# A change to a kernel

A Trainium2 kernel in Tile for eight cores. Each change is traced through the code before it is run; then its result is given, and at the end why.

## The inputs

From the reference program:

~~~python
kernel_name = 'mk_perceiver_d1_seqx_r4_0a1b65'
~~~

The reference program's inputs, by name, type and shape, before any split over the cores:

~~~text
x: bfloat16 [8, 64, 256]
ctx_1024: bfloat16 [8, 1601, 256]
L0_xattn_Wq: bfloat16 [256, 256]
L0_xattn_Wk: bfloat16 [256, 256]
L0_xattn_Wv: bfloat16 [256, 256]
L0_xattn_gru_wih: bfloat16 [768, 256]
L0_xattn_gru_whh: bfloat16 [768, 256]
L0_xattn_gru_bih: bfloat16 [768]
L0_xattn_gru_bhh: bfloat16 [768]
L0_xattn_slot_norm_w: bfloat16 [256]
L0_xattn_input_norm_w: bfloat16 [256]
L0_attn_Wq: bfloat16 [256, 1024]
L0_attn_Wkv: bfloat16 [256, 2048]
L0_attn_Wout: bfloat16 [1024, 256]
L0_attn_b_out: bfloat16 [256]
L0_attn_pos_emb: bfloat16 [64, 64]
L0_ffn_gate_w: bfloat16 [256, 8]
L0_ffn_gate_up_w: bfloat16 [8, 256, 1024]
L0_ffn_down_w: bfloat16 [8, 512, 256]
~~~

## The kernel

This version passes the check below.

~~~python
from concourse import mybir
dt = mybir.dt
F32, BF16, I16 = dt.float32, dt.bfloat16, dt.int16
A = mybir.AluOpType
AF = mybir.ActivationFunctionType
AX = mybir.AxisListType
NLE = "natural_log_exp_and_others"
def input_shard_spec():
    ax = ("core_a", "core_b", "hbm")
    return {"x": (ax, None, None), "ctx_1024": (ax, None, None)}
class Ordered:
    def __init__(self, tc, eng):
        self._tc, self._eng = tc, eng
    def __getattr__(self, name):
        f = getattr(self._eng, name)
        tc = self._tc
        def call(*a, **k):
            r = f(*a, **k)
            tc.keep_in_program_order(r)
            return r
        return call
def kernel(tc, ins, outs):
    nc = tc.nc
    out = outs[0]
    ins = {k: v[tuple(slice(None) for _ in v.shape)] for k, v in ins.items()}
    V, S, G, T, Q = (Ordered(tc, e) for e in (nc.vector, nc.scalar, nc.gpsimd, nc.tensor, nc.sync))
    NT = 13
    GR = [(0, 4), (4, 9), (9, 13)]
    def mm(o, l, r, start, stop):
        T.matmul(o, l, r, start=start, stop=stop, skip_group_check=True)
    with tc.sbuf_pool(name="sb", bufs=1) as sp, tc.psum_pool(name="ps", bufs=1) as pp:
        def sb(shape, d, name):
            return sp.tile(shape, d, name=name)
        cnt = [0]
        def ps(bank, shape, d=F32):
            cnt[0] += 1
            return pp.tile(shape, d, tag="b%d" % bank, name="ps%d" % cnt[0])
        xs = sb([64, 256], BF16, "xs")
        P = sb([128, NT, 256], BF16, "P")
        ctx = ins["ctx_1024"]
        cm = ctx[0, 0:1536, :].rearrange("(t p) d -> p t d", p=128)
        Q.dma_start(out=P[:, 0:4, :], in_=cm[:, 0:4, :])
        S.dma_start(out=xs[:], in_=ins["x"][0, :, :])
        Q.dma_start(out=P[:, 7:10, :], in_=cm[:, 7:10, :])
        S.dma_start(out=P[:, 4:7, :], in_=cm[:, 4:7, :])
        S.preload_act_table_set(NLE)
        ones = sb([128, 128], BF16, "ones")
        V.memset(ones[:], 1.0)
        V.memset(P[:, 12, :], 0.0)
        Q.dma_start(out=P[:, 10:12, :], in_=cm[:, 10:12, :])
        Q.dma_start(out=P[0:65, 12, :], in_=ctx[0, 1536:1601, :])
        def loadw(name, shape, src, eng=None):
            t = sb(shape, BF16, name)
            (eng or Q).dma_start(out=t[:], in_=src)
            return t
        def warm(bank, n, dep=None):
            pd_ = ps(bank, [128, 512])
            for i in range(n):
                if dep is None:
                    mm(pd_[:], ones[:], ones[:].unsqueeze(1).to_broadcast([128, 4, 128]), True, True)
                else:
                    mm(pd_[:, 0:256], ones[:], dep, True, True)
        Wq = loadw("Wq", [128, 2, 256], ins["L0_xattn_Wq"].rearrange("(c p) e -> p c e", p=128))
        Wk = loadw("Wk", [128, 2, 256], ins["L0_xattn_Wk"].rearrange("(c p) e -> p c e", p=128))
        whT = sb([128, 2, 768], BF16, "whT")
        wiT = sb([128, 2, 768], BF16, "wiT")
        for c in range(2):
            Q.dma_start_transpose(out=wiT[:, c, :], in_=ins["L0_xattn_gru_wih"][:, c * 128:(c + 1) * 128])
        Wv = loadw("Wv", [128, 2, 256], ins["L0_xattn_Wv"].rearrange("(c p) e -> p c e", p=128))
        for c in range(2):
            Q.dma_start_transpose(out=whT[:, c, :], in_=ins["L0_xattn_gru_whh"][:, c * 128:(c + 1) * 128])
        idf = sb([128, 128], F32, "idf")
        G.memset(idf[:], 0.0)
        G.affine_select(out=idf[:], in_=idf[:], compare_op=A.not_equal, fill=1.0, base=0, pattern=[[-1, 128]], channel_multiplier=1)
        idb = sb([128, 128], BF16, "idb")
        G.tensor_copy(idb[:], idf[:])
        slr = loadw("slr", [1, 256], ins["L0_xattn_slot_norm_w"].unsqueeze(0), G)
        inr = loadw("inr", [1, 256], ins["L0_xattn_input_norm_w"].unsqueeze(0), G)
        onef = sb([1, 128], F32, "onef")
        V.memset(onef[:], 1.0)
        epsf = sb([1, 64], F32, "epsf")
        V.memset(epsf[:], 1e-6)
        o256 = sb([128, 128], BF16, "o256")
        V.memset(o256[:], 1.0 / 256)
        negI = sb([128, 128], BF16, "negI")
        V.tensor_scalar(negI[:], idf[:], -1.0, None, A.mult)
        bihr = loadw("bihr", [1, 768], ins["L0_xattn_gru_bih"].unsqueeze(0), G)
        bhhr = loadw("bhhr", [1, 768], ins["L0_xattn_gru_bhh"].unsqueeze(0), G)
        ssq = sb([128, NT], F32, "ssq")
        rsP = sb([128, NT], F32, "rsP")
        Pn = sb([128, NT, 256], BF16, "Pn")
        PT = sb([128, 2, NT * 128], BF16, "PT")
        scr = sb([128, NT, 256], BF16, "scr")
        def stat(t, eng):
            if eng is S:
                S.activation(scr[:, t, :], P[:, t, :], AF.Square, accum_out=ssq[:, t:t + 1])
            else:
                V.scalar_tensor_tensor(scr[:, t, :], P[:, t, :], 1.0, P[:, t, :], A.mult, A.mult, accum_out=ssq[:, t:t + 1])
        def rstd(g):
            g0, g1 = GR[g]
            S.activation(rsP[:, g0:g1], ssq[:, g0:g1], AF.Ln, bias=1e-6, scale=1.0 / 256)
            S.activation(rsP[:, g0:g1], rsP[:, g0:g1], AF.Exp, scale=-0.5)
        def norm(t, eng=None):
            (eng or V).tensor_scalar(Pn[:, t, :], P[:, t, :], rsP[:, t:t + 1], None, A.mult)
        def tr(dst, g, c):
            g0, g1 = GR[g]
            for t in range(g0, g1):
                T.transpose(dst[:, (t - g0) * 128:(t - g0 + 1) * 128], Pn[:, t, c * 128:(c + 1) * 128], idb[:])
        def ptv(g, src):
            g0, g1 = GR[g]
            V.tensor_scalar(PT[:, 0, g0 * 128:g1 * 128], src[0], cols[:, 2:3], None, A.mult)
            S.activation(PT[:, 1, g0 * 128:g1 * 128], src[1], AF.Copy, scale=cols[:, 3:4])
        def qproj(pq, src):
            for d in range(2):
                for e in range(2):
                    mm(pq[:, d, :], Am[:, e, d * 128:(d + 1) * 128], src[:, e, :], e == 0, e == 1)
        st = sb([64, 6], F32, "st")
        mv = sb([64, 2], F32, "mv")
        rs0 = sb([64, 1], F32, "rs0")
        ms0 = sb([64, 1], F32, "ms0")
        rs1 = sb([64, 1], F32, "rs1")
        x0 = sb([64, 256], F32, "x0")
        snb = sb([64, 256], BF16, "snb")
        cols = sb([128, 4], F32, "cols")
        xT = sb([128, 2, 64], F32, "xT")
        h = sb([128, 2, 64], F32, "h0")
        hb = sb([128, 2, 64], BF16, "hb0")
        sn = sb([128, 2, 64], BF16, "sn")
        Am = sb([128, 2, 256], BF16, "Am")
        wcT = sb([128, 2, 768], BF16, "wcT")
        qT = sb([128, 2, 64], BF16, "qT0")
        warm(0, 9)
        stat(1, S)
        stat(0, V)
        V.bn_stats(st[:], xs[:])
        V.bn_aggr(mv[:], st[:])
        S.activation(rs0[:], mv[:, 1:2], AF.Ln, bias=1e-5)
        S.activation(rs0[:], rs0[:], AF.Exp, scale=-0.5)
        stat(2, V)
        stat(3, S)
        V.tensor_scalar(ms0[:], mv[:, 1:2], rs0[:, 0:1], rs0[:, 0:1], A.mult, A.mult)
        pcol = ps(2, [128, 4])
        for c in range(2):
            mm(pcol[:, c:c + 1], slr[0:1, c * 128:(c + 1) * 128], ones[0:1, 0:1], c == 0, True)
        for c in range(2):
            mm(pcol[:, 2 + c:3 + c], inr[0:1, c * 128:(c + 1) * 128], ones[0:1, 0:1], False, True)
        pxt = ps(0, [128, 4, 64], BF16)
        for c in range(2):
            T.transpose(pxt[:, 2 + c, :], xs[:, c * 128:(c + 1) * 128], idb[0:64, 0:64])
        rstd(0)
        S.activation(rs1[:], ms0[:], AF.Ln, bias=1e-6)
        S.activation(rs1[:], rs1[:], AF.Exp, scale=-0.5)
        stat(5, S)
        stat(7, S)
        stat(4, V)
        V.tensor_scalar(cols[:, 0:2], pcol[:, 0:2], 1.0 / 16, None, A.mult)
        V.tensor_copy(cols[:, 2:4], pcol[:, 2:4])
        norm(3, G)
        for t in range(3):
            norm(t)
        V.tensor_tensor(rs1[:], rs1[:], rs0[:], A.mult)
        V.tensor_scalar(snb[:], xs[:], mv[:, 0:1], rs1[:, 0:1], A.subtract, A.mult)
        stat(6, V)
        stat(8, V)
        rstd(1)
        pa = ps(6, [128, 2, 256])
        for e in range(2):
            for c in range(2):
                mm(pa[:, e, :], Wq[:, c, e * 128:(e + 1) * 128], Wk[:, c, :], c == 0, c == 1)
        V.tensor_scalar(Am[:, 0, :], pa[:, 0, :], cols[:, 0:1], None, A.mult)
        S.activation(Am[:, 1, :], pa[:, 1, :], AF.Copy, scale=cols[:, 1:2])
        ptg = ps(7, [128, 2, 512], BF16)
        tr(ptg[:, 0, :], 0, 0)
        for c in range(2):
            T.transpose(pxt[:, c, :], snb[:, c * 128:(c + 1) * 128], idb[0:64, 0:64])
        tr(ptg[:, 1, :], 0, 1)
        warm(1, 2)
        V.tensor_copy(sn[:], pxt[:, 0:2, :])
        pq0 = ps(3, [128, 2, 64])
        qproj(pq0, sn)
        warm(1, 2)
        ptv(0, (ptg[:, 0, :], ptg[:, 1, :]))
        norm(8, G)
        V.tensor_copy(qT[:], pq0[:])
        for t in range(4, 8):
            norm(t)
        stat(9, S)
        stat(11, S)
        stat(10, V)
        stat(12, V)
        rstd(2)
        p4, p5 = ps(4, [128, 640], BF16), ps(5, [128, 640], BF16)
        SB = (2, 3, 6)
        for it in range(3):
            if it == 1:
                GR[:] = [(0, 5), (5, 10), (10, 13)]
            ex = sb([128, NT, 64], BF16, "ex%d" % it)
            w = sb([128, NT, 64], BF16, "w%d" % it)
            mx = sb([128, NT], BF16, "mx%d" % it)
            sm = sb([128, NT], F32, "sm%d" % it)
            r2 = sb([128, NT, 2], BF16, "r2%d" % it)
            sc = {}
            def score(g):
                t0, t1 = GR[g]
                sc[g] = ps(SB[g], [128, t1 - t0, 64])
                for t in range(t0, t1):
                    for c in range(2):
                        mm(sc[g][:, t - t0, :], PT[:, c, t * 128:(t + 1) * 128], qT[:, c, :], t == t0 and c == 0, False)
            def smax(g):
                t0, t1 = GR[g]
                V.tensor_reduce(mx[:, t0:t1], sc[g][:], AX.X, A.max)
            def sneg(g):
                t0, t1 = GR[g]
                mm(sc[g][:], negI[:], mx[:, t0:t1].unsqueeze(2).to_broadcast([128, t1 - t0, 64]), False, True)
            def sexp(g):
                t0, t1 = GR[g]
                S.activation(ex[:, t0:t1, :], sc[g][:], AF.Exp)
            def ssum(g):
                t0, t1 = GR[g]
                V.tensor_reduce(sm[:, t0:t1], ex[:, t0:t1, :], AX.X, A.add)
            def srec(g):
                t0, t1 = GR[g]
                with nc.allow_low_precision(reason="softmax reciprocal feeds a bf16 product"):
                    V.reciprocal(r2[:, t0:t1, :], sm[:, t0:t1].unsqueeze(2).to_broadcast([128, t1 - t0, 2]))
            def smul(g, eng):
                t0, t1 = GR[g]
                eng.tensor_tensor(
                    w[:, t0:t1, :].rearrange("p t (a b) -> p t a b", b=2),
                    ex[:, t0:t1, :].rearrange("p t (a b) -> p t a b", b=2),
                    r2[:, t0:t1, :].unsqueeze(2).to_broadcast([128, t1 - t0, 32, 2]), A.mult)
            def hidden_gates():
                first = True
                for c in range(6):
                    if c < 4:
                        mm(g1[:, c, :], bihr[0:1, c * 128:(c + 1) * 128], ones[0:1, 0:64], first, False)
                        first = False
                    mm(g1[:, c, :], bhhr[0:1, c * 128:(c + 1) * 128], ones[0:1, 0:64], False, False)
                for c in range(2):
                    mm(g2[:, c, :], bihr[0:1, (4 + c) * 128:(5 + c) * 128], ones[0:1, 0:64], c == 0, False)
                for c in range(6):
                    for e in range(2):
                        mm(g1[:, c, :], whT[:, e, c * 128:(c + 1) * 128], hb[:, e, :], False, c == 5 and e == 1)
            if it == 0:
                score(0)
                norm(12, G)
                tr(p4, 1, 0)
                tr(p5, 1, 1)
                warm(1, 2)
                ptv(1, (p4[:], p5[:]))
                smax(0)
                sneg(0)
                for t in range(9, 12):
                    norm(t)
                G.tensor_scalar(x0[:], xs[:], mv[:, 0:1], rs0[:, 0:1], A.subtract, A.mult)
                score(1)
                sexp(0)
                ptg = ps(7, [128, 2, 512], BF16)
                tr(ptg[:, 0, :], 2, 0)
                tr(ptg[:, 1, :], 2, 1)
                smax(1)
                ptv(2, (ptg[:, 0, :], ptg[:, 1, :]))
                sneg(1)
                pw0, pw1 = ps(4, [128, 512]), ps(5, [128, 512])
                pw2 = ps(1, [128, 2, 256])
                for d in range(2):
                    for pw, o, n in (((pw0, pw1)[d], 0, 512), (pw2[:, d, :], 512, 256)):
                        for c in range(2):
                            mm(pw[:], Wv[:, c, d * 128:(d + 1) * 128], wiT[:, c, o:o + n], c == 0, c == 1)
                score(2)
                ph0 = ps(7, [128, 2, 64])
                for c in range(2):
                    T.transpose(ph0[:, c, :], x0[:, c * 128:(c + 1) * 128], idf[0:64, 0:64])
                ssum(0)
                sexp(1)
                srec(0)
                smax(2)
                sneg(2)
                warm(3, 2)
                smul(0, V)
                S.copy(h[:], ph0[:])
                S.copy(xT[:], pxt[:, 2:4, :])
                G.tensor_copy(hb[:], h[:])
                ssum(1)
                sexp(2)
                S.activation(wcT[:, 0, 0:512], pw0[:], AF.Copy, scale=cols[:, 2:3])
                srec(1)
                V.tensor_scalar(wcT[:, 1, 0:512], pw1[:], cols[:, 3:4], None, A.mult)
                smul(1, V)
                ssum(2)
                for d in range(2):
                    S.activation(wcT[:, d, 512:768], pw2[:, d, :], AF.Copy, scale=cols[:, 2 + d:3 + d])
                g1 = ps(4, [128, 6, 64])
                g2 = ps(5, [128, 2, 64])
                pcs = ps(0, [128, 64])
                pu = ps(7, [128, 2, 64])
            else:
                sq = sb([128, 2, 64], BF16, "sq%d" % it)
                V.tensor_tensor(sq[:], hb[:], hb[:], A.mult)
                pq = ps(1, [128, 2, 64])
                qproj(pq, hb)
                pss = ps(0, [128, 64])
                for c in range(2):
                    mm(pss[:], o256[:], sq[:, c, :], c == 0, c == 1)
                rs = sb([128, 64], F32, "rs%d" % it)
                S.activation(rs[:], pss[:], AF.Ln, bias=1e-6)
                S.activation(rs[:], rs[:], AF.Exp, scale=-0.5)
                g1 = ps(4, [128, 6, 64])
                g2 = ps(5, [128, 2, 64])
                hidden_gates()
                V.tensor_tensor(h[:], nn[:], az[:], A.add)
                qT = sb([128, 2, 64], BF16, "qT%d" % it)
                V.tensor_tensor(qT[:], pq[:], rs[:].unsqueeze(1).to_broadcast([128, 2, 64]), A.mult)
                score(0)
                score(1)
                smax(0)
                sneg(0)
                score(2)
                smax(1)
                sneg(1)
                sexp(0)
                smax(2)
                sneg(2)
                sexp(1)
                sexp(2)
                ssum(0)
                srec(0)
                ssum(1)
                smul(0, V)
                srec(1)
                ssum(2)
                smul(1, V)
                pcs = ps(0, [128, 64])
                pu = ps(7, [128, 2, 64])
                warm(1, 2)
            mm(pcs[:], onef[0:1, :], epsf[0:1, :], True, False)
            def accum(g):
                t0, t1 = GR[g]
                for t in range(t0, t1):
                    k = 65 if t == 12 else 128
                    mm(pcs[:], ones[0:k, :], w[0:k, t, :], False, t == 12)
                for t in range(t0, t1):
                    k = 65 if t == 12 else 128
                    for c in range(2):
                        mm(pu[:, c, :], Pn[0:k, t, c * 128:(c + 1) * 128], w[0:k, t, :], t == 0 and c == 0, t == 12)
            accum(0)
            if it == 0:
                hidden_gates()
            hh2 = sb([128, 2, 64], F32, "hh%d" % it)
            G.tensor_scalar(hh2[:], h[:], 0.5, None, A.mult)
            accum(1)
            srec(2)
            smul(2, V)
            accum(2)
            rc = sb([128, 64], F32, "rc%d" % it)
            V.reciprocal(rc[:], pcs[:])
            u = sb([128, 2, 64], BF16, "u%d" % it)
            V.tensor_tensor(u[:], pu[:], rc[:].unsqueeze(1).to_broadcast([128, 2, 64]), A.mult)
            for c in (0, 1, 4, 5, 2, 3):
                for e in range(2):
                    dst = g1[:, c, :] if c < 4 else g2[:, c - 4, :]
                    mm(dst, wcT[:, e, c * 128:(c + 1) * 128], u[:, e, :], False, e == 1)
            warm(1, 7 if it else 6)
            tr_ = sb([128, 2, 64], F32, "tr%d" % it)
            tz = sb([128, 2, 64], F32, "tz%d" % it)
            S.activation(tr_[:], g1[:, 0:2, :], AF.Tanh, scale=0.5)
            S.activation(tz[:], g1[:, 2:4, :], AF.Tanh, scale=0.5)
            n1 = sb([128, 2, 64], F32, "n1%d" % it)
            V.scalar_tensor_tensor(n1[:], tr_[:], 1.0, g1[:, 4:6, :], A.add, A.mult)
            V.scalar_tensor_tensor(n1[:], n1[:], 0.5, g2[:], A.mult, A.add)
            nn = sb([128, 2, 64], F32, "nn%d" % it)
            S.activation(nn[:], n1[:], AF.Tanh)
            S.preload_act_table_set(NLE)
            az = sb([128, 2, 64], F32, "az%d" % it)
            cz = sb([128, 2, 64], F32, "cz%d" % it)
            V.scalar_tensor_tensor(az[:], tz[:], 1.0, hh2[:], A.add, A.mult)
            V.tensor_scalar(cz[:], tz[:], -0.5, 0.5, A.mult, A.add)
            V.tensor_tensor(nn[:], nn[:], cz[:], A.mult)
            h = sb([128, 2, 64], F32, "h%d" % (it + 1))
            if it < 2:
                hb = sb([128, 2, 64], BF16, "hb%d" % (it + 1))
                V.tensor_tensor(hb[:], nn[:], az[:], A.add)
            if it == 0:
                aWq = loadw("aWq", [128, 2, 1024], ins["L0_attn_Wq"].rearrange("(c p) e -> p c e", p=128))
                aWkv = loadw("aWkv", [128, 2, 2048], ins["L0_attn_Wkv"].rearrange("(c p) e -> p c e", p=128))
                pos = sb([128, 65], BF16, "pos")
                for hh in range(2):
                    Q.dma_start(out=pos[hh * 64:(hh + 1) * 64, 0:64], in_=ins["L0_attn_pos_emb"])
                Wo = loadw("Wo", [128, 8, 256], ins["L0_attn_Wout"].rearrange("(c p) e -> p c e", p=128))
                bor = loadw("bor", [1, 256], ins["L0_attn_b_out"].unsqueeze(0))
                gw = loadw("gw", [128, 2, 8], ins["L0_ffn_gate_w"].rearrange("(c p) e -> p c e", p=128))
                gu = sb([128, 8, 2, 1024], BF16, "gu")
                dw = sb([128, 8, 4, 256], BF16, "dw")
                for e in range(8):
                    Q.dma_start(out=gu[:, e, :, :], in_=ins["L0_ffn_gate_up_w"][e, :, :].rearrange("(c p) h -> p c h", p=128))
                for e in range(0, 8, 2):
                    Q.dma_start(out=dw[:, e:e + 2, :, :], in_=ins["L0_ffn_down_w"][e:e + 2, :, :].rearrange("e (c p) h -> p e c h", p=128))
                U = sb([65, 64], BF16, "U")
                G.memset(U[:], 0.5)
                G.affine_select(out=U[0:64, :], in_=U[0:64, :], compare_op=A.is_ge, fill=0.0, base=0, pattern=[[1, 64]], channel_multiplier=-1)
                urow = sb([1, 64], F32, "urow")
                G.iota(urow[:], pattern=[[1, 64]], base=1, channel_multiplier=0, allow_small_or_imprecise_dtypes=True)
                G.tensor_scalar(U[64:65, :], urow[:], 0.5, None, A.mult)
                iot = sb([128, 4, 64], I16, "iot")
                G.iota(iot[:], pattern=[[0, 4], [1, 64]], base=0, channel_multiplier=0, allow_small_or_imprecise_dtypes=True)
                qb = sb([128, 8, 128], BF16, "qb")
                G.memset(qb[:], 0.0)
                gt = sb([65, 8, 128], BF16, "gt")
                G.memset(gt[64:65, :, :], 1.0)
            if it == 1:
                every = sb([64, 8, 256], BF16, "every")
                G.memset(every[:, 0, 0:2], 0.0)
                G.tensor_copy(pos[:, 64:65], pos[:, 63:64])
                posED = sb([128, 64, 2], BF16, "posED")
                G.tensor_copy(posED[:, :, 0], pos[:, 0:64])
                G.tensor_tensor(posED[:, :, 1], pos[:, 1:65], pos[:, 0:64], A.subtract)
        def layernorm_T(xres, nm, fill):
            both = sb([128, 2, 2, 64], BF16, nm + "b")
            S.copy(both[:, :, 0, :], xres[:])
            V.tensor_tensor(both[:, :, 1, :], xres[:], xres[:], A.mult)
            pst = ps(0, [128, 2, 64])
            for c in range(2):
                mm(pst[:], o256[:], both[:, c, :, :], c == 0, c == 1)
            fill()
            m2 = sb([128, 64], F32, nm + "m2")
            S.activation(m2[:], pst[:, 0, :], AF.Square)
            xc = sb([128, 2, 64], F32, nm + "c")
            V.tensor_tensor(xc[:], xres[:], pst[:, 0, :].unsqueeze(1).to_broadcast([128, 2, 64]), A.subtract)
            V.tensor_tensor(m2[:], pst[:, 1, :], m2[:], A.subtract)
            V.tensor_scalar(m2[:], m2[:], 0.0, None, A.max)
            S.activation(m2[:], m2[:], AF.Ln, bias=1e-5)
            S.activation(m2[:], m2[:], AF.Exp, scale=-0.5)
            y = sb([128, 2, 64], BF16, nm + "y")
            V.tensor_tensor(y[:], xc[:], m2[:].unsqueeze(1).to_broadcast([128, 2, 64]), A.mult)
            return y
        xa = sb([128, 2, 64], F32, "xa")
        G.tensor_tensor(xa[:], xT[:], az[:], A.add)
        x1 = sb([128, 2, 64], F32, "x1")
        V.tensor_tensor(x1[:], nn[:], xa[:], A.add)
        y = layernorm_T(x1, "la", lambda: warm(6, 6))
        S.preload_act_table_set("exp_and_others")
        pq = ps(1, [128, 8, 64])
        pk = ps(2, [128, 8, 64])
        kT = sb([128, 8, 64], BF16, "kT")
        HS = (slice(0, 4), slice(4, 8))
        yrev = y[:, :, ::-1]
        yr = sb([128, 2, 64], BF16, "yr")
        G.tensor_copy(yr[:], yrev)
        for hs in range(2):
            for c in range(4 * hs, 4 * hs + 4):
                for e in range(2):
                    mm(pq[:, c, :], aWq[:, e, c * 128:(c + 1) * 128], y[:, e, :], e == 0, e == 1)
            for c in range(4 * hs, 4 * hs + 4):
                for e in range(2):
                    mm(pk[:, c, :], aWkv[:, e, c * 128:(c + 1) * 128], yrev[:, e, :], e == 0, e == 1)
            V.tensor_copy(qb[0:64, HS[hs], 0:64], pq[0:64, HS[hs], :])
            S.copy(qb[64:128, HS[hs], 64:128], pq[64:128, HS[hs], :])
            V.tensor_scalar(kT[:, HS[hs], :], pk[:, HS[hs], :], 0.125, None, A.mult)
        pP = ps(7, [128, 8, 64])
        pvb = (0, 2)
        vv = sb([64, 1024], BF16, "vv")
        pst = [ps(3, [64, 4, 128]), ps(4, [64, 4, 128])]
        ped = [ps(5, [128, 4, 64, 2]), ps(6, [128, 4, 64, 2])]
        ED = [sb([128, 4, 64, 2], BF16, "ED%d" % b) for b in range(2)]
        def simT(b):
            for c in range(4):
                mm(pst[b][:, c, :], kT[:, 4 * b + c, :], qb[:, 4 * b + c, :], c == 0, True)
            S.activation(gt[0:64, HS[b], :], pst[b][:], AF.Tanh, scale=0.5)
        def edm(b):
            for c in range(4):
                mm(ped[b][:, c, :, :], qb[:, 4 * b + c, :], posED[:], c == 0, True)
        def csum(b):
            for c in range(4 * b, 4 * b + 4):
                mm(pP[:, c, :], gt[:, c, :], U[:], c == 0, False)
        simT(0)
        edm(0)
        V.tensor_copy(ED[0][:], ped[0][:])
        simT(1)
        csum(0)
        edm(1)
        S.copy(ED[1][:], ped[1][:])
        csum(1)
        for o in range(2):
            pv = ps(pvb[o], [64, 512])
            for e in range(2):
                mm(pv[:], yr[:, e, :], aWkv[:, e, 1024 + o * 512:1024 + (o + 1) * 512], e == 0, e == 1)
            S.copy(vv[:, o * 512:(o + 1) * 512], pv[:])
        psim = [ps(1, [128, 4, 64]), ps(3, [128, 4, 64])]
        for c in range(8):
            mm(psim[c // 4][:, c % 4, :], qb[:, c, :], kT[:, c, :], c % 4 == 0, False)
        nI = [sb([128, 4, 64], I16, "nI%d" % b) for b in range(2)]
        nB = [sb([128, 4, 64], BF16, "nB%d" % b) for b in range(2)]
        sw = {(b, k): sb([128, 4, 64], I16, "sw%d%d" % (b, k)) for b in range(2) for k in range(6)}
        tmp = [sb([128, 4, 32], F32, "tmp%d" % b) for b in range(2)]
        cur = [ED[b][:].rearrange("p c t k -> p c (t k)").bitcast(F32) for b in range(2)]
        def msub(b, k, eng):
            w2 = 1 << k
            if k == 5:
                eng.tensor_tensor(sw[b, k][:, :, 32:64], iot[:, :, 32:64], nI[b][:, :, 32:33].to_broadcast([128, 4, 32]), A.subtract)
                return
            if k == 0:
                eng.tensor_tensor(sw[b, k][:], iot[:], nI[b][:], A.subtract)
                return
            vw = lambda a: a.rearrange("p c (n l) -> p (c n) l", l=w2)
            eng.tensor_tensor(vw(sw[b, k][:]), vw(iot[:]),
                              vw(nI[b][:])[:, :, 0:1].to_broadcast([128, 4 * 64 // w2, w2]), A.subtract)
        def mand(b, k):
            a = sw[b, k][:, :, 32:64] if k == 5 else sw[b, k][:]
            V.tensor_scalar(a, a, 1 << k, None, A.bitwise_and)
        def stage_views(b, k):
            w2 = 1 << k
            f = lambda a: a.rearrange("p c (n s l) -> p (c n) s l", s=2, l=w2)
            return f(cur[b]), f(sw[b, k][:]), tmp[b][:].rearrange("p c (n l) -> p (c n) l", l=w2)
        def tcopy(b, k):
            cv, sv, tv = stage_views(b, k)
            S.copy(tv, cv[:, :, 0, :])
        def pred0(b, k):
            if k == 5:
                V.copy_predicated(cur[b][:, :, 32:64], sw[b, k][:, :, 32:64], cur[b][:, :, 0:32])
                return
            cv, sv, tv = stage_views(b, k)
            V.copy_predicated(cv[:, :, 0, :], sv[:, :, 0, :], cv[:, :, 1, :])
        def pred1(b, k):
            cv, sv, tv = stage_views(b, k)
            V.copy_predicated(cv[:, :, 1, :], sv[:, :, 1, :], tv)
        for b in range(2):
            V.tensor_scalar(nI[b][:], pP[:, HS[b], :], 0.50001, 0.0, A.subtract, A.max)
            msub(b, 5, V)
            mand(b, 5)
        for k in (4, 3, 2, 1):
            for b in range(2):
                msub(b, k, G)
        for b in range(2):
            pred0(b, 5)
            tcopy(b, 4)
        for b in range(2):
            S.copy(nB[b][:], nI[b][:])
            mm(pP[:, HS[b], :], negI[:], nB[b][:], False, True)
        for b in range(2):
            msub(b, 0, V)
        def finish(b):
            fb = sb([128, 4, 64], BF16, "fb%d" % b)
            V.tensor_tensor(fb[:], pP[:, HS[b], :], ED[b][:, :, :, 1], A.mult)
            mm(psim[b][:], idb[:], ED[b][:, :, :, 0], False, False)
            mm(psim[b][:], idb[:], fb[:], False, False)
        mand(0, 4)
        mand(1, 4)
        for k in (4, 3, 2, 1, 0):
            pred0(0, k)
            if k:
                mand(0, k - 1)
            else:
                warm(5, 4, sw[1, 0][:].rearrange("p c s -> p (c s)").bitcast(BF16))
            pred1(0, k)
            if k:
                tcopy(0, k - 1)
                warm(5, 4, sw[0, k - 1][:].rearrange("p c s -> p (c s)").bitcast(BF16))
            pred0(1, k)
            if k:
                mand(1, k - 1)
            else:
                finish(0)
            pred1(1, k)
            if k:
                tcopy(1, k - 1)
        finish(1)
        ea, mxa, sma, ra, at = ([sb(s, d, "%s%d" % (n, b)) for b in range(2)] for n, s, d in (
            ("ea", [128, 4, 64], BF16), ("mxa", [128, 4], BF16), ("sma", [128, 4], F32), ("ra", [128, 4, 2], BF16), ("at", [128, 4, 64], BF16)))
        for b in range(2):
            V.tensor_reduce(mxa[b][:], psim[b][:], AX.X, A.max)
            mm(psim[b][:], negI[:], mxa[b][:].unsqueeze(2).to_broadcast([128, 4, 64]), False, True)
            S.activation(ea[b][:], psim[b][:], AF.Exp)
        S.preload_act_table_set(NLE)
        aT = sb([64, 8, 128], BF16, "aT")
        oT = sb([128, 8, 64], BF16, "oT")
        pxo = ps(7, [128, 2, 64])
        for c in range(2):
            mm(pxo[:, c, :], bor[0:1, c * 128:(c + 1) * 128], ones[0:1, 0:64], c == 0, False)
        pat = [ps(4, [64, 4, 128], BF16), ps(0, [64, 4, 128], BF16)]
        po = [ps(5, [128, 4, 128]), ps(6, [128, 4, 128])]
        for b in range(2):
            V.tensor_reduce(sma[b][:], ea[b][:], AX.X, A.add)
            with nc.allow_low_precision(reason="softmax reciprocal feeds a bf16 product"):
                V.reciprocal(ra[b][:], sma[b][:].unsqueeze(2).to_broadcast([128, 4, 2]))
            V.tensor_tensor(at[b][:].rearrange("p t (a b) -> p t a b", b=2), ea[b][:].rearrange("p t (a b) -> p t a b", b=2),
                            ra[b][:].unsqueeze(2).to_broadcast([128, 4, 32, 2]), A.mult)
            for c in range(4):
                T.transpose(pat[b][:, c, :], at[b][:, c, :], idb[:])
        for b in range(2):
            (V.tensor_copy if b else S.copy)(aT[:, HS[b], :], pat[b][:])
            for c in range(4):
                cc = 4 * b + c
                mm(po[b][:, c, :], vv[:, cc * 128:(cc + 1) * 128], aT[:, cc, :], c == 0, True)
        for b in range(2):
            V.tensor_copy(oT[0:64, HS[b], :], po[b][0:64, :, 0:64])
            S.copy(oT[64:128, HS[b], :], po[b][64:128, :, 64:128])
            for c in range(2):
                for k in range(4 * b, 4 * b + 4):
                    mm(pxo[:, c, :], Wo[:, k, c * 128:(c + 1) * 128], oT[:, k, :], False, c == 1 and k == 7)
        x2 = sb([128, 2, 64], F32, "x2")
        V.tensor_tensor(x2[:], pxo[:], x1[:], A.add)
        px2 = ps(5, [64, 256])
        def x2rows():
            for c in range(2):
                mm(px2[:, c * 128:(c + 1) * 128], x2[:, c, :], idf[:], c == 0, True)
            warm(6, 4)
        y = layernorm_T(x2, "lf", x2rows)
        S.preload_act_table_set("silu_and_others")
        pl = ps(1, [64, 8])
        for c in range(2):
            mm(pl[:], y[:, c, :], gw[:, c, :], c == 0, c == 1)
        acc = sb([64, 256], F32, "acc")
        S.copy(acc[:], px2[:])
        lg = sb([64, 8], F32, "lg")
        V.tensor_copy(lg[:], pl[:])
        t8 = sb([64, 8], F32, "t8")
        V.max(t8[:], lg[:])
        nb_ = sb([64, 1], F32, "nb")
        V.tensor_scalar(nb_[:], t8[:, 0:1], t8[:, 1:2], -0.5, A.add, A.mult)
        tw = sb([64, 8], F32, "tw")
        S.activation(tw[:], lg[:], AF.Tanh, bias=nb_[:, 0:1])
        V.tensor_scalar(tw[:], tw[:], 0.5, 0.5, A.mult, A.add)
        gm = sb([64, 8], F32, "gm")
        V.scalar_tensor_tensor(gm[:], lg[:], t8[:, 1:2], tw[:], A.is_ge, A.mult)
        ob = sb([64, 256], BF16, "ob")
        BK = (2, 3, 4, 5, 6)
        hid, pd = {}, {}
        def gateup(e):
            pgu = ps(BK[e % 5], [128, 8, 64])
            for k in range(8):
                for c in range(2):
                    mm(pgu[:, k, :], gu[:, e, c, k * 128:(k + 1) * 128], y[:, c, :], c == 0, c == 1)
            sg = sb([128, 4, 64], BF16, "sg%d" % e)
            S.activation(sg[:], pgu[:, 0:4, :], AF.Silu)
            hid[e] = sb([128, 4, 64], BF16, "hid%d" % e)
            V.tensor_tensor(hid[e][:], sg[:], pgu[:, 4:8, :], A.mult)
        def down(e):
            p = ps((7, 1)[e % 2], [64, 256])
            for k in range(4):
                mm(p[:], hid[e][:, k, :], dw[:, e, k, :], k == 0, k == 3)
            V.scalar_tensor_tensor((ob if e == 7 else acc)[:], p[:], gm[:, e:e + 1], acc[:], A.mult, A.add)
        for e in range(8):
            gateup(e)
            if e >= 2:
                down(e - 2)
        down(6)
        down(7)
        with tc.collective(replica_groups=[list(range(8))], shared_outs=[every[:]], sems=1) as cc:
            (recv,) = cc.sems
            cc.remote_dma_broadcast_einops(every[:], ob[:], remote_sem=recv, repeat="R p f -> S p R f")
            cc.wait_inc(recv, 16, acquire=[every[:]])
        nc.sync.dma_start(out=out[:, :, :].rearrange("b t d -> t b d"), in_=every[:])
~~~

## The check

Each version is built for the chip and then run in the instruction-level simulator with its race detector on. The run must end, and the outputs must be finite and agree with the reference within bounds. A version can fail by a data race, a semaphore race, a deadlock, NaN or inf, wrong values, a read of memory that it has not written, or a refusal by the build. The simulator fills memory that was never written with NaN and refuses most reads of bytes that still belong to an earlier tile. Tile gives a tile its slot at its first write; tiles of one tag take their slots in the order in which the code first writes them, while other ready work may be reordered; a deadlock over slots is found when the kernel is built.

## Change 1, to the kernel above

~~~diff
--- before.py
+++ after.py
@@ -156,6 +156,7 @@
         V.tensor_scalar(cols[:, 0:2], pcol[:, 0:2], 1.0 / 16, None, A.mult)
         V.tensor_copy(cols[:, 2:4], pcol[:, 2:4])
         norm(3, G)
+        G.tensor_scalar(x0[:], xs[:], mv[:, 0:1], rs0[:, 0:1], A.subtract, A.mult)
         for t in range(3):
             norm(t)
         V.tensor_tensor(rs1[:], rs1[:], rs0[:], A.mult)
@@ -169,33 +170,36 @@
                 mm(pa[:, e, :], Wq[:, c, e * 128:(e + 1) * 128], Wk[:, c, :], c == 0, c == 1)
         V.tensor_scalar(Am[:, 0, :], pa[:, 0, :], cols[:, 0:1], None, A.mult)
         S.activation(Am[:, 1, :], pa[:, 1, :], AF.Copy, scale=cols[:, 1:2])
-        ptg = ps(7, [128, 2, 512], BF16)
-        tr(ptg[:, 0, :], 0, 0)
+        p4, p5 = ps(4, [128, 512], BF16), ps(5, [128, 512], BF16)
+        tr(p4, 0, 0)
         for c in range(2):
             T.transpose(pxt[:, c, :], snb[:, c * 128:(c + 1) * 128], idb[0:64, 0:64])
-        tr(ptg[:, 1, :], 0, 1)
+        tr(p5, 0, 1)
         warm(1, 2)
         V.tensor_copy(sn[:], pxt[:, 0:2, :])
         pq0 = ps(3, [128, 2, 64])
         qproj(pq0, sn)
         warm(1, 2)
-        ptv(0, (ptg[:, 0, :], ptg[:, 1, :]))
+        ptv(0, (p4[:], p5[:]))
         norm(8, G)
+        norm(4)
+        norm(5)
         V.tensor_copy(qT[:], pq0[:])
-        for t in range(4, 8):
-            norm(t)
+        norm(6)
+        norm(7)
         stat(9, S)
         stat(11, S)
         stat(10, V)
         stat(12, V)
         rstd(2)
-        p4, p5 = ps(4, [128, 640], BF16), ps(5, [128, 640], BF16)
+        p4, p5 = ps(7, [128, 640], BF16), ps(6, [128, 640], BF16)
         SB = (2, 3, 6)
         for it in range(3):
             if it == 1:
                 GR[:] = [(0, 5), (5, 10), (10, 13)]
             ex = sb([128, NT, 64], BF16, "ex%d" % it)
             w = sb([128, NT, 64], BF16, "w%d" % it)
+            nmx = sb([128, 3], F32, "nmx%d" % it)
             mx = sb([128, NT], BF16, "mx%d" % it)
             sm = sb([128, NT], F32, "sm%d" % it)
             r2 = sb([128, NT, 2], BF16, "r2%d" % it)
@@ -228,74 +232,87 @@
                     w[:, t0:t1, :].rearrange("p t (a b) -> p t a b", b=2),
                     ex[:, t0:t1, :].rearrange("p t (a b) -> p t a b", b=2),
                     r2[:, t0:t1, :].unsqueeze(2).to_broadcast([128, t1 - t0, 32, 2]), A.mult)
+            def gate(c, inp):
+                return g2[:, c, :] if c < 2 else g3[:, c - 2, :] if c < 4 else g1[:, c - 4 + (2 if inp else 0), :]
+            def bias(row, c, inp, first):
+                mm(gate(c, inp), row[0:1, c * 128:(c + 1) * 128], ones[0:1, 0:64], first, False)
+            def whid(c):
+                for e in range(2):
+                    mm(gate(c, False), whT[:, e, c * 128:(c + 1) * 128], hb[:, e, :], False, False)
             def hidden_gates():
-                first = True
-                for c in range(6):
-                    if c < 4:
-                        mm(g1[:, c, :], bihr[0:1, c * 128:(c + 1) * 128], ones[0:1, 0:64], first, False)
-                        first = False
-                    mm(g1[:, c, :], bhhr[0:1, c * 128:(c + 1) * 128], ones[0:1, 0:64], False, False)
-                for c in range(2):
-                    mm(g2[:, c, :], bihr[0:1, (4 + c) * 128:(5 + c) * 128], ones[0:1, 0:64], c == 0, False)
-                for c in range(6):
-                    for e in range(2):
-                        mm(g1[:, c, :], whT[:, e, c * 128:(c + 1) * 128], hb[:, e, :], False, c == 5 and e == 1)
+                for c in (0, 1, 4, 5):
+                    bias(bihr, c, True, c in (0, 4))
+                    bias(bhhr, c, False, False)
+                for c in (0, 1, 4, 5):
+                    whid(c)
+            def hidden_z():
+                for c in (2, 3):
+                    bias(bihr, c, True, c == 2)
+                    bias(bhhr, c, False, False)
+                    whid(c)
             if it == 0:
                 score(0)
                 norm(12, G)
                 tr(p4, 1, 0)
                 tr(p5, 1, 1)
-                warm(1, 2)
-                ptv(1, (p4[:], p5[:]))
+                warm(1, 1)
+                ph0 = ps(1, [128, 2, 64])
+                for c in range(2):
+                    T.transpose(ph0[:, c, :], x0[:, c * 128:(c + 1) * 128], idf[0:64, 0:64])
+                S.copy(h[:], ph0[:])
+                S.copy(xT[:], pxt[:, 2:4, :])
+                V.tensor_scalar(PT[:, 0, 512:1152], p4[:], cols[:, 2:3], None, A.mult)
+                V.tensor_scalar(PT[:, 1, 512:1152], p5[:], cols[:, 3:4], None, A.mult)
                 smax(0)
                 sneg(0)
                 for t in range(9, 12):
                     norm(t)
-                G.tensor_scalar(x0[:], xs[:], mv[:, 0:1], rs0[:, 0:1], A.subtract, A.mult)
                 score(1)
                 sexp(0)
-                ptg = ps(7, [128, 2, 512], BF16)
-                tr(ptg[:, 0, :], 2, 0)
-                tr(ptg[:, 1, :], 2, 1)
+                p4, p5 = ps(4, [128, 512], BF16), ps(5, [128, 512], BF16)
+                tr(p4, 2, 0)
+                tr(p5, 2, 1)
                 smax(1)
-                ptv(2, (ptg[:, 0, :], ptg[:, 1, :]))
+                G.tensor_copy(hb[:], h[:])
+                ptv(2, (p4[:], p5[:]))
                 sneg(1)
-                pw0, pw1 = ps(4, [128, 512]), ps(5, [128, 512])
+                score(2)
+                g1 = ps(4, [128, 4, 64])
+                g2 = ps(5, [128, 2, 64])
+                hidden_gates()
+                pw0, pw1 = ps(7, [128, 512]), ps(0, [128, 512])
                 pw2 = ps(1, [128, 2, 256])
-                for d in range(2):
+                def wcmm(d):
                     for pw, o, n in (((pw0, pw1)[d], 0, 512), (pw2[:, d, :], 512, 256)):
                         for c in range(2):
                             mm(pw[:], Wv[:, c, d * 128:(d + 1) * 128], wiT[:, c, o:o + n], c == 0, c == 1)
-                score(2)
-                ph0 = ps(7, [128, 2, 64])
-                for c in range(2):
-                    T.transpose(ph0[:, c, :], x0[:, c * 128:(c + 1) * 128], idf[0:64, 0:64])
+                wcmm(0)
                 ssum(0)
                 sexp(1)
                 srec(0)
                 smax(2)
                 sneg(2)
-                warm(3, 2)
-                smul(0, V)
-                S.copy(h[:], ph0[:])
-                S.copy(xT[:], pxt[:, 2:4, :])
-                G.tensor_copy(hb[:], h[:])
+                wcmm(1)
+                smul(0, G)
+                S.activation(wcT[:, 0, 0:512], pw0[:], AF.Copy, scale=cols[:, 2:3])
                 ssum(1)
                 sexp(2)
-                S.activation(wcT[:, 0, 0:512], pw0[:], AF.Copy, scale=cols[:, 2:3])
                 srec(1)
-                V.tensor_scalar(wcT[:, 1, 0:512], pw1[:], cols[:, 3:4], None, A.mult)
                 smul(1, V)
                 ssum(2)
+                srec(2)
+                smul(2, V)
+                S.activation(wcT[:, 1, 0:512], pw1[:], AF.Copy, scale=cols[:, 3:4])
                 for d in range(2):
                     S.activation(wcT[:, d, 512:768], pw2[:, d, :], AF.Copy, scale=cols[:, 2 + d:3 + d])
-                g1 = ps(4, [128, 6, 64])
-                g2 = ps(5, [128, 2, 64])
+                g3 = ps(2, [128, 2, 64])
+                hidden_z()
                 pcs = ps(0, [128, 64])
                 pu = ps(7, [128, 2, 64])
             else:
                 sq = sb([128, 2, 64], BF16, "sq%d" % it)
-                V.tensor_tensor(sq[:], hb[:], hb[:], A.mult)
+                for c in range(2):
+                    V.tensor_tensor(sq[:, c, :], hb[:, c, :], hb[:, c, :], A.mult)
                 pq = ps(1, [128, 2, 64])
                 qproj(pq, hb)
                 pss = ps(0, [128, 64])
@@ -304,81 +321,86 @@
                 rs = sb([128, 64], F32, "rs%d" % it)
                 S.activation(rs[:], pss[:], AF.Ln, bias=1e-6)
                 S.activation(rs[:], rs[:], AF.Exp, scale=-0.5)
-                g1 = ps(4, [128, 6, 64])
+                g1 = ps(4, [128, 4, 64])
                 g2 = ps(5, [128, 2, 64])
                 hidden_gates()
-                V.tensor_tensor(h[:], nn[:], az[:], A.add)
+                V.tensor_tensor(h[:], nc_[:], az[:], A.add)
                 qT = sb([128, 2, 64], BF16, "qT%d" % it)
                 V.tensor_tensor(qT[:], pq[:], rs[:].unsqueeze(1).to_broadcast([128, 2, 64]), A.mult)
                 score(0)
                 score(1)
                 smax(0)
+                score(2)
                 sneg(0)
-                score(2)
                 smax(1)
                 sneg(1)
                 sexp(0)
-                smax(2)
-                sneg(2)
+                t2, t3 = GR[2]
+                V.tensor_reduce(nmx[:], sc[2][:], AX.X, A.max, negate=True)
                 sexp(1)
-                sexp(2)
+                for t in range(t2, t3):
+                    S.activation(ex[:, t, :], sc[2][:, t - t2, :], AF.Exp, bias=nmx[:, t - t2:t - t2 + 1], accum_out=sm[:, t:t + 1])
                 ssum(0)
                 srec(0)
                 ssum(1)
-                smul(0, V)
+                smul(0, G)
                 srec(1)
-                ssum(2)
+                srec(2)
                 smul(1, V)
+                smul(2, V)
+                g3 = ps(2, [128, 2, 64])
+                hidden_z()
+                warm(1, 1)
                 pcs = ps(0, [128, 64])
                 pu = ps(7, [128, 2, 64])
-                warm(1, 2)
             mm(pcs[:], onef[0:1, :], epsf[0:1, :], True, False)
+            def colsum(g):
+                for t in range(*GR[g]):
+                    k = 65 if t == 12 else 128
+                    mm(pcs[:], r2[0:k, t, 0:1].to_broadcast([k, 128]), ex[0:k, t, :], False, t == 12)
             def accum(g):
                 t0, t1 = GR[g]
-                for t in range(t0, t1):
-                    k = 65 if t == 12 else 128
-                    mm(pcs[:], ones[0:k, :], w[0:k, t, :], False, t == 12)
-                for t in range(t0, t1):
-                    k = 65 if t == 12 else 128
-                    for c in range(2):
+                for c in range(2):
+                    for t in range(t0, t1):
+                        k = 65 if t == 12 else 128
                         mm(pu[:, c, :], Pn[0:k, t, c * 128:(c + 1) * 128], w[0:k, t, :], t == 0 and c == 0, t == 12)
+            colsum(0)
+            colsum(1)
+            colsum(2)
             accum(0)
-            if it == 0:
-                hidden_gates()
+            accum(1)
+            accum(2)
             hh2 = sb([128, 2, 64], F32, "hh%d" % it)
             G.tensor_scalar(hh2[:], h[:], 0.5, None, A.mult)
-            accum(1)
-            srec(2)
-            smul(2, V)
-            accum(2)
             rc = sb([128, 64], F32, "rc%d" % it)
             V.reciprocal(rc[:], pcs[:])
             u = sb([128, 2, 64], BF16, "u%d" % it)
             V.tensor_tensor(u[:], pu[:], rc[:].unsqueeze(1).to_broadcast([128, 2, 64]), A.mult)
             for c in (0, 1, 4, 5, 2, 3):
                 for e in range(2):
-                    dst = g1[:, c, :] if c < 4 else g2[:, c - 4, :]
-                    mm(dst, wcT[:, e, c * 128:(c + 1) * 128], u[:, e, :], False, e == 1)
+                    mm(gate(c, True), wcT[:, e, c * 128:(c + 1) * 128], u[:, e, :], False, e == 1)
             warm(1, 7 if it else 6)
-            tr_ = sb([128, 2, 64], F32, "tr%d" % it)
-            tz = sb([128, 2, 64], F32, "tz%d" % it)
-            S.activation(tr_[:], g1[:, 0:2, :], AF.Tanh, scale=0.5)
-            S.activation(tz[:], g1[:, 2:4, :], AF.Tanh, scale=0.5)
-            n1 = sb([128, 2, 64], F32, "n1%d" % it)
-            V.scalar_tensor_tensor(n1[:], tr_[:], 1.0, g1[:, 4:6, :], A.add, A.mult)
-            V.scalar_tensor_tensor(n1[:], n1[:], 0.5, g2[:], A.mult, A.add)
-            nn = sb([128, 2, 64], F32, "nn%d" % it)
-            S.activation(nn[:], n1[:], AF.Tanh)
+            f3 = lambda nm: sb([128, 2, 64], F32, "%s%d" % (nm, it))
+            tr_, tz, na, nb2, nn, nc_, az, cz = (f3(x) for x in ("tr", "tz", "na", "nb2", "nn", "nc", "az", "cz"))
+            for c in range(2):
+                S.activation(tr_[:, c, :], g2[:, c, :], AF.Tanh, scale=0.5)
+            S.activation(tz[:], g3[:], AF.Tanh, scale=0.5)
+            for c in range(2):
+                V.scalar_tensor_tensor(na[:, c, :], tr_[:, c, :], 1.0, g1[:, c, :], A.add, A.mult)
+            for c in range(2):
+                V.scalar_tensor_tensor(nb2[:, c, :], na[:, c, :], 0.5, g1[:, 2 + c, :], A.mult, A.add)
+            for c in range(2):
+                S.activation(nn[:, c, :], nb2[:, c, :], AF.Tanh)
             S.preload_act_table_set(NLE)
-            az = sb([128, 2, 64], F32, "az%d" % it)
-            cz = sb([128, 2, 64], F32, "cz%d" % it)
             V.scalar_tensor_tensor(az[:], tz[:], 1.0, hh2[:], A.add, A.mult)
             V.tensor_scalar(cz[:], tz[:], -0.5, 0.5, A.mult, A.add)
-            V.tensor_tensor(nn[:], nn[:], cz[:], A.mult)
+            for c in range(2):
+                V.tensor_tensor(nc_[:, c, :], nn[:, c, :], cz[:, c, :], A.mult)
             h = sb([128, 2, 64], F32, "h%d" % (it + 1))
             if it < 2:
                 hb = sb([128, 2, 64], BF16, "hb%d" % (it + 1))
-                V.tensor_tensor(hb[:], nn[:], az[:], A.add)
+                for c in range(2):
+                    V.tensor_tensor(hb[:, c, :], nc_[:, c, :], az[:, c, :], A.add)
             if it == 0:
                 aWq = loadw("aWq", [128, 2, 1024], ins["L0_attn_Wq"].rearrange("(c p) e -> p c e", p=128))
                 aWkv = loadw("aWkv", [128, 2, 2048], ins["L0_attn_Wkv"].rearrange("(c p) e -> p c e", p=128))
@@ -435,7 +457,7 @@
         xa = sb([128, 2, 64], F32, "xa")
         G.tensor_tensor(xa[:], xT[:], az[:], A.add)
         x1 = sb([128, 2, 64], F32, "x1")
-        V.tensor_tensor(x1[:], nn[:], xa[:], A.add)
+        V.tensor_tensor(x1[:], nc_[:], xa[:], A.add)
         y = layernorm_T(x1, "la", lambda: warm(6, 6))
         S.preload_act_table_set("exp_and_others")
         pq = ps(1, [128, 8, 64])
~~~

### Trace

1. The diff in order.
 - `x0` moves up on G, after `norm(3, G)`.
 - The group-0 transposes go from bank 7 to banks 4 and 5. The norms on V are interleaved with the `qT` copy. The 640-column `p4, p5` go to banks 7 and 6. `nmx` [128,3] F32 is new.
 - The gate helpers are rewritten: `g1` [128,4,64] bank 4, `g2` [128,2,64] bank 5, new `g3` [128,2,64] bank 2.
 - First trip: `ph0` moves to bank 1, `pw0`/`pw1` to banks 7/0, `hidden_gates()` comes earlier, `smul(0, G)`.
 - Later trips: group 2 uses a negated max as the Exp bias, with `accum_out` into `sm`.
 - `colsum` replaces the `ones` sums; `accum` swaps its loops; gate arithmetic is split by `c`; `nc_` replaces in-place `nn`.

2. `x0` on G reads `xs`, `mv`, `rs0`. `V.bn_aggr(mv[:], st[:])` and the Exp into `rs0` both stand before it. It has no PSUM operand, so G may run it. Its reader is the `ph0` transpose, later in the code.

3. Does each early transpose fit? `p4` [128,512] BF16 takes 1024 bytes and group 0 has tiles 0..3, so columns 0..511. Group 1 has tiles 4..8: 640 columns, 1280 bytes of a 2048-byte bank. The open-coded `PT[:, 0, 512:1152]` is 4*128 to 9*128, as `ptv(1)` would give. Group 2 is (9,13) in trip 0, 512 columns again.

4. Can a tag stall? First-write order per bank, through trip 0:
 - Bank 0: warm, `pxt`, `pw1`, `pcs`. `pxt` is last read by `S.copy(xT[:], pxt[:, 2:4, :])`, before `wcmm(1)`; `pw1` is read by the S copy into `wcT[:, 1, 0:512]`, before `pcs`.
 - Bank 1: warms, `ph0`, `pw2`, warm. `ph0` is read by S into `h`; `pw2` by S into `wcT`.
 - Bank 2: `pcol`, `sc[0]`, `g3`; `sexp(0)` precedes `hidden_z()`.
 - Bank 3: `pq0`, then `sc[1]`; `qT` is copied out before.
 - Bank 4: `p4`, `p4`, `g1`; bank 5: `p5`, `p5`, `g2`. `ptv(0)` and `ptv(2)` read them first.
 - Bank 6: `pa`, `p5`, `sc[2]`. Bank 7: `p4`, `pw0`, `pu`.
 Every last reader stands before the next tile's first write in the code.

5. Could the in-order engine streams still form a cycle? T runs score(0), tr group 1, `ph0`, sneg(0), score(1), tr group 2, sneg(1), score(2), hidden_gates. V runs the two PT scalings, smax(0), norms 9..11, smax(1), its half of ptv(2), ssum(0), srec(0), smax(2). S runs `h`, `xT`, sexp(0), its half of ptv(2), sexp(1). G runs norm(12), `hb`, then smul(0). Every need points backward in program order: tr group 2 needs norms 9..12, hidden_gates needs `hb`, which needs `ph0`. No cycle appears.

6. Are the gate accumulators started correctly? `bias(bihr, c, True, c in (0, 4))`:
 - c=0: `g2[:,0]` with start, then bhhr adds. c=1: `g2[:,1]` without start.
 - c=4: `g1[:,2]` with start; bhhr goes to `g1[:,0]` without start. c=5: `g1[:,3]`, then `g1[:,1]`.
 The Trainium skill's PSUM page says a first_mm matmul clears the bits of the whole bank on its quadrants, and a matmul without it overwrites where the bit is clear. So `g2[:,1]`, `g1[:,0]`, `g1[:,3]` and `g1[:,1]` overwrite once, then add. No second start falls in either bank while it is open. `hidden_z` starts only at c=2 in `g3`; c=3 overwrites.

7. Does the arithmetic still match a GRU? `whid(4)` goes to `g1[:,0]`, the hidden n part; the input part goes to `g1[:,2]`. `na=(tr+1)*g1[:,c]` and `nb2=na*0.5+g1[:,2+c]` give i_n + r*h_n. The r gates sit in `g2`, z in `g3`, each holding both biases. The update is `nc_ + az`; the next trip's `h`, and `x1`, both read `nc_`. No later read of the old in-place `nn` product remains.

8. Closures: `gate` looks up `g1, g2, g3` at call time. In trip 1 `hidden_gates()` precedes the new `g3`, but it touches only c in (0,1,4,5), hence not `g3`. `hb` is the tile written at the previous trip's end.

9. Group 2 in trips 1 and 2: GR[2] is (10,13), three columns, matching `nmx` [128,3]. The reduction gives -max, and `bias=nmx[:, t-t2:...]` covers indices 0, 1, 2. `accum_out=sm[:, t:t+1]` writes columns 10..12, which `srec(2)` reads; the dropped `ssum(2)` wrote the same columns. `mx` columns 10..12 have no reader left. Scores on partitions 65..127 of tile 12 are 0, since `V.memset(P[:, 12, :], 0.0)` precedes the 65-row DMA, so Exp gives 1 and the sum 64.
 `negate=True` is a keyword unused elsewhere in the print; the Trainium skill does not say whether the builder has it. Trip 0 leaves its `nmx` unwritten and unread, as `h` made at it=2 is left in the passing code.

10. `colsum`: the stationary is `r2[0:k, t, 0:1].to_broadcast([k, 128])`, the moving operand `ex[0:k, t, :]`. Each output row is the sum over p of r2*ex, the former sum of `w` without its rounding. A column step of 0 lies inside the step range the TensorE page gives for fast weight load; both operands are bf16. r2 for group 2 is now written before `colsum(2)` in both branches. `pcs` is started by the eps matmul and closed at t=12.

11. `accum`: c=0,t=0 starts `pu`; c=1,t=0 does not start, so its cleared bits make it overwrite. Later groups add with no start. `wcmm(1)` clears bits in `pw2`'s bank after `pw2[:,0]` is complete; the data stays.

12. `smul(0, G)`: `w`, `ex`, `r2` are all in SBUF, with three free dimensions, the pattern V already ran. `w` group 0 from G and groups 1, 2 from V are disjoint columns, and the `accum` reads are dependencies that Tile tracks.

13. `wcT` is complete before `u` is used: [0,0:512], [1,0:512] and both 512:768 slices. SBUF growth is two 512-byte tiles and a 12-byte tile per trip, about 3 KiB against a total below the limit.

14. Weighing: no fault was found. The riskiest new access is the split of the n gate across `g1[:,0:2]` and `g1[:,2:4]` under one start, closed by `bias(bihr, c, True, c in (0, 4))` being the bank's first matmul. What remains is the build's acceptance of `negate=True` and of a broadcast stationary operand. The version is forecast to pass.

Verdict before the run: it passes the check (chance of passing: 84 in 100).

### Result

The version passed the check.

## Why change 1 passed

A near version deadlocked:

~~~text
concourse.bass_interp.DeadlockException: Deadlock detected!
Tile ps31_573 (needed by I-574, InstMatmult from kernel.py::18) is waiting for a slot of tag 'b2' of pool 'ps' (bufs=1); all of that tag's slots are held by ps30_545.
If the tiles on a line above must be live at the same time, raise bufs= for their tag or give some of them another tag.
Core 0, ins I-575, InstMatmult from kernel.py::18 deadlocked waiting for instruction I-574, InstMatmult from kernel.py::18 to start in instruction I-575
Core 0, ins I-576, InstMatmult from kernel.py::18 deadlocked waiting for instruction I-575, InstMatmult from kernel.py::18 to start in instruction I-576
~~~

From that version to this one (the hunks that bear on the fault; 10 others are left out):

~~~diff
--- before.py
+++ after.py
@@ -233,16 +233,22 @@
                     ex[:, t0:t1, :].rearrange("p t (a b) -> p t a b", b=2),
                     r2[:, t0:t1, :].unsqueeze(2).to_broadcast([128, t1 - t0, 32, 2]), A.mult)
-            def gate(c):
-                return g3[:, c - 2, :] if c in (2, 3) else g1[:, c, :]
+            def gate(c, inp):
+                return g2[:, c, :] if c < 2 else g3[:, c - 2, :] if c < 4 else g1[:, c - 4 + (2 if inp else 0), :]
+            def bias(row, c, inp, first):
+                mm(gate(c, inp), row[0:1, c * 128:(c + 1) * 128], ones[0:1, 0:64], first, False)
+            def whid(c):
+                for e in range(2):
+                    mm(gate(c, False), whT[:, e, c * 128:(c + 1) * 128], hb[:, e, :], False, False)
             def hidden_gates():
-                for c in range(6):
-                    if c < 4:
-                        mm(gate(c), bihr[0:1, c * 128:(c + 1) * 128], ones[0:1, 0:64], c in (0, 2), False)
-                    mm(gate(c), bhhr[0:1, c * 128:(c + 1) * 128], ones[0:1, 0:64], False, False)
-                for c in range(2):
-                    mm(g2[:, c, :], bihr[0:1, (4 + c) * 128:(5 + c) * 128], ones[0:1, 0:64], c == 0, False)
-                for c in range(6):
-                    for e in range(2):
-                        mm(gate(c), whT[:, e, c * 128:(c + 1) * 128], hb[:, e, :], False, c == 5 and e == 1)
+                for c in (0, 1, 4, 5):
+                    bias(bihr, c, True, c in (0, 4))
+                    bias(bhhr, c, False, False)
+                for c in (0, 1, 4, 5):
+                    whid(c)
+            def hidden_z():
+                for c in (2, 3):
+                    bias(bihr, c, True, c == 2)
+                    bias(bhhr, c, False, False)
+                    whid(c)
             if it == 0:
                 score(0)
@@ -314,7 +322,6 @@
                 S.activation(rs[:], pss[:], AF.Ln, bias=1e-6)
                 S.activation(rs[:], rs[:], AF.Exp, scale=-0.5)
-                g1 = ps(4, [128, 6, 64])
+                g1 = ps(4, [128, 4, 64])
                 g2 = ps(5, [128, 2, 64])
-                g3 = ps(SB[0], [128, 2, 64])
                 hidden_gates()
                 V.tensor_tensor(h[:], nc_[:], az[:], A.add)
@@ -342,7 +349,9 @@
                 smul(1, V)
                 smul(2, V)
+                g3 = ps(2, [128, 2, 64])
+                hidden_z()
+                warm(1, 1)
                 pcs = ps(0, [128, 64])
                 pu = ps(7, [128, 2, 64])
-                warm(1, 2)
             mm(pcs[:], onef[0:1, :], epsf[0:1, :], True, False)
             def colsum(g):
~~~

The tight place is bank 2 in trips 1 and 2. `SB = (2, 3, 6)` gives it to `sc[0]`, and `g3` shares its tag on a pool with `bufs=1`. `g3` stays live until `S.activation(tz[:], g3[:], AF.Tanh, scale=0.5)`, which needs `u`, which comes from the scores.

The near version created `g3 = ps(SB[0], [128, 2, 64])` before `hidden_gates()`, whose loop wrote it for c in 2 and 3, all ahead of `score(0)`. So `g3` held b2, and `score(0)` waited for a release that only its own results could bring. The message says a tile waits for tag 'b2' held by ps30_545. The numbers fit: the 27 ids between tile 545 and tile 573 are the 24 matmuls of the near version's `hidden_gates()`, the two V instructions on `h` and `qT`, and the `qT` tile, so ps30 is a later trip's `g3` and ps31 its `sc[0]`. I-575 and I-576 wait in a chain behind I-574.

This version limits `hidden_gates()` to c in (0, 1, 4, 5) and puts `g3 = ps(2, [128, 2, 64])` with `hidden_z()` after `smul(2, V)`. `sc[0]`'s last reader, `sexp(0)`, then stands before `g3`'s first write, and `g3` is read by the tanh before the next trip's `score(0)`. The rule comes from the check's text: tiles of one tag are first written in code order. The message confirms the deadlock. Trip 0 is harmless in this version, since `score(0)` precedes `g3`; the near version's trip 0 is not printed.

On a chip. No chip run of this version is shown, and a pass in the simulator leaves that open.

The trace in hindsight. Steps 4 and 5 carry the verdict, but both stop at trip 0. For bank 2 they close `pcol`, `sc[0]`, `g3` and do not walk trips 1 and 2, where the near version stuck. Step 8 notes that `hidden_gates()` comes before `g3` and avoids it, but uses this only for the name lookup, not for the slot. Step 14 therefore names another place as riskiest. The result settles the doubts of steps 9, 10 and 14: the build takes `negate=True` and the broadcast stationary operand. Step 13's limit on the total was asserted without a sum; the pass shows that it fits.

To carry over. When an accumulator shares a one-slot PSUM tag with a tile that its own result depends on, walk that tag's first writes and last reads through a later loop trip as well, and check that the accumulator's first write comes after the other tile's last read.
